# ViT tower: patch embedding, multi-head attention, one routed expert per image

A Trainium2 kernel in raw Bass, and a series of changes to it. Each change is traced through the code, then its result is given.

The kernel runs eight images of 3138 tokens through embedding, normalisation, eight-head attention, a projection and one expert chosen by routing. PE computes scores and probability-times-value products, the scalar engine takes exponentials, DVE drains banks and normalises, Pool stages the values and SP issues the DMAs. Work for the next image (`A_PIECES`) and for the previous one (`C_PIECES`) is placed at key tiles of the current image's heads, in the third bank of `S[0]` or `S[1]`. If a bound on the scores exceeds the `SAFE` threshold, `maxima` and `maxima_job` compute row maxima that `shift_s` carries into the scores. The engines are ordered by counting semaphores, many of which start from a value that SP adds.

## The inputs

The reference program's inputs, by name, type and shape:

~~~text
x: float32 [8, 3, 224, 224]
cls_tok: float32 [1, 1, 128]
L0_tok_W: float32 [128, 48]
L0_tok_b: float32 [128]
L0_tok_cls: float32 [1, 1, 128]
L0_attn_Wqkv: float32 [384, 128]
L0_attn_bqkv: float32 [384]
L0_attn_Wproj: float32 [128, 128]
L0_attn_bproj: float32 [128]
L0_ffn_Wg: float32 [128, 16]
L0_ffn_bg: float32 [16]
L0_ffn_We: float32 [16, 128, 128]
L0_ffn_be: float32 [16, 128]
~~~

## The kernel

This version passes the check below. Parts that the changes do not touch are left out, as marked.

~~~python
from contextlib import ExitStack
import concourse.bass as bass
from concourse import mybir
F32 = mybir.dt.float32
BF16 = mybir.dt.bfloat16
U32 = mybir.dt.uint32
ALU = mybir.AluOpType
ACT = mybir.ActivationFunctionType
AX = mybir.AxisListType
ds = bass.ds
B = 8
IMG, PATCH = 224, 4
GRID = IMG // PATCH
NP_ = GRID * GRID
N = NP_ + 2
C = 128
FEAT = 3 * PATCH * PATCH
HEADS, HD = 8, 16
GH = B * HEADS
EXPERTS = 16
P = 128
NT = -(-N // P)
LAST = N - P * (NT - 1)
GROUPS = [(g, min(4, NT - 4 * g)) for g in range(-(-NT // 4))]
NG = len(GROUPS)
EPS = 1e-5
SCALE = HD ** -0.5
THETA = 10000.0
CW = 448
NC = N // CW
CHUNKS = [(c * CW, CW if c < NC - 1 else N - CW * (NC - 1)) for c in range(NC)]
CMAX = CHUNKS[-1][1]
UNITS = [(0, 512, 2, 256), (1024, 512, 2, 256), (N - 1092, 364, 3, 273)]
NU = len(UNITS)
UMAX = 1092
OFF = [0, 256, 512]
OW = 512 + 273
UPH = NU * NT
UPI = UPH * HEADS
A_KINDS = ["embed", "turn", "value", "query", "key"]
A_PIECES = [(kind, i) for kind in A_KINDS for i in range(NG)]
NA = len(A_PIECES)
C_PIECES = ([("project", i) for i in range(NG)] + [("turn", i) for i in range(NG)] +
            [("route", 0), ("gate", 0)] + [("expert", i) for i in range(NG)])
NCP = len(C_PIECES)
A_AT = {h: dict(zip((2, 5, 8, 11, 14, 17, 20), range(NG * h, NG * h + NG))) for h in range(5)}
C_AT = {5: dict(zip((5, 8, 11, 14, 17, 20, 22), range(0, NG))),
        6: dict(zip((2, 5, 8, 11, 14, 17, 20, 22), range(NG, 2 * NG + 1))),
        7: dict(zip((3, 7, 9, 12, 14, 17, 20, 22), range(2 * NG + 1, NCP)))}
MAXIMA_AT = (5, 1)
NMAX = 7
WMAX = 449
MAX_AT = [min(c * (WMAX - 1), N - WMAX) for c in range(NMAX)]
AGG_STEPS = 16
C_STEPS = AGG_STEPS + 2 + 1 + NG + 2 + 2
MPI = HEADS * NT * NMAX
Q_ROWS = [0, 1, 2, 0, 1, 0]
K_ROWS = [0, 0, 0, 1, 1, 2]
PAIRS = len(Q_ROWS)
KR = PAIRS * HD
SHIFT_ROWS = 2
KS = KR + SHIFT_ROWS
NSH = NT * P
LOADS = 2 * PAIRS + 1
SAFE = 60.0
def wait_apart(engine, sem, count, passed):
    engine.wait_ge(sem, count)
    engine.sem_inc(passed, 1)
def rows_of(t):
    return LAST if t == NT - 1 else P
def vit_tower(nc, io, out):
    def dram(name, shape, dt=F32):
        return nc.dram_tensor(name, shape, dt, kind="Internal").ap()
    qk_s = dram("qk_scratch", (B, 2, 3, C, N), BF16)
# ... lines 75 to 79 left out
    def following(b, k=1):
        return nc.s_assert_within(b + k, k, B - 1, skip_runtime_bounds_check_because="the If around it sees to it")
    def previous(b):
        return nc.s_assert_within(b - 1, 0, B - 2, skip_runtime_bounds_check_because="the If around it sees to it")
    ctx = ExitStack()
    with ctx:
        def sb(name, shape, dt=F32):
            return ctx.enter_context(nc.sbuf_tensor(name, shape, dt))
        def sem(name):
            return ctx.enter_context(nc.semaphore(name))
        WE = sb("WE", [3 + FEAT, C])
        WQK = sb("WQK", [C, 2, C])
        BQK = sb("BQK", [C, 2])
        WV = sb("WV", [C, C])
        BV = sb("BV", [P, C])
        COS = sb("COS", [C, N])
        SIN = sb("SIN", [C, N])
        ident = sb("ident", [P, P])
        WP = sb("WP", [C, C])
        BP = sb("BP", [P, C])
        WG = sb("WG", [C, EXPERTS])
        BG = sb("BG", [1, EXPERTS])
        ones = sb("ones", [1, P])
        WROW = sb("WROW", [C, 2, C])
        HSUM = sb("HSUM", [C, HEADS])
# ... lines 105 to 111 left out
        DX = sb("DX", [C, N])
        XS, DEN = DX[0:3 + FEAT, :], DX
        H = sb("H", [P, NT, C])
        XN = sb("XN", [P, NT, C])
        XNT = sb("XNT", [C, N])
        VRES = sb("VRES", [P, NT * C])
        V = VRES[:, :].rearrange("p (h t d) -> p h t d", h=HEADS, d=HD)
        H1 = VRES[:, :].rearrange("p (t c) -> p t c", c=C)
        KQM = VRES[:, :].bitcast(BF16)
        KM, QM = KQM[0:KR, 0:N], KQM[0:KR, N:2 * N]
        PARTS = sb("PARTS", [C, 2 * 3 * N], BF16)
        NUM = PARTS[:, 0:2 * N].bitcast(F32)
        def part(side, p, s, w):
            at = (3 * side + p) * N + s
            return PARTS[:, at:at + w]
        STATS = sb("STATS", [P, NT, 6])
        MV = sb("MV", [P, NT, 2])
        RSTD = sb("RSTD", [P, NT])
        NEWT = sb("NEWT", [P, NT])
        QB = sb("QB", [C, CMAX])
        QSH = sb("QSH", [C, CMAX])
        QF = sb("QF", [C, CMAX])
        RF = sb("RF", [C, CMAX])
        MXC = sb("MXC", [P, NMAX])
        MX = sb("MX", [P, NT])
        NM = sb("NM", [P, NT])
        NHL = sb("NHL", [P, SHIFT_ROWS, NT], BF16)
# ... lines 139 to 149 left out
        WS = sb("WS", [C, C])
        BS = sb("BS", [1, C])
        KA = [sb(f"KA{i}", [KS, N], BF16) for i in range(2)]
        QA = [sb(f"QA{i}", [KS, N], BF16) for i in range(2)]
        VH = [sb(f"VH{i}", [P, NT, HD]) for i in range(2)]
        VST = [sb(f"VST{i}", [P, 2 * HD]) for i in range(2)]
        E = [sb(f"E{u}", [P, UMAX]) for u in range(NU)]
        OB = [sb(f"OB{i}", [P, OW]) for i in range(2)]
        S = [ctx.enter_context(nc.psum_tensor(f"S{i}", [P, 3, 512], F32)) for i in range(2)]
        PO = [ctx.enter_context(nc.psum_tensor(f"PO{i}", [P, 512], F32)) for i in range(2)]
# ... lines 160 to 176 left out
        m_scored = sem("m_scored")
        m_reduced = sem("m_reduced")
        m_chain = sem("m_chain")
        m_split = sem("m_split")
        m_stored = sem("m_stored")
        qk_in = [sem(f"qk_in{i}") for i in range(2)]
        v_in = [sem(f"v_in{i}") for i in range(2)]
        scores = sem("scores")
        probs = sem("probs")
        used = sem("used")
        v_staged = sem("v_staged")
        o_out = [sem(f"o_out{i}") for i in range(2)]
        o_stored = [sem(f"o_stored{i}") for i in range(2)]
        num_in = sem("num_in")
        h_in = sem("h_in")
        c_issued = sem("c_issued")
        c_drained = sem("c_drained")
        c_chain = sem("c_chain")
        attn_ready = sem("attn_ready")
        xn2_ready = sem("xn2_ready")
        routed = sem("routed")
        ex_done = sem("ex_done")
        expert_in = sem("expert_in")
        out_stored = sem("out_stored")
        block = ctx.enter_context(nc.Block())
        @block.sync
        def _(sp):
            for s, v in ((scores, 1), (used, 4), (v_staged, 1), (o_out[0], 1), (o_out[1], 1), (o_stored[0], 16),
                         (o_stored[1], 16), (attn_ready, 1), (out_stored, 64), (m_reduced, 1), (m_stored, 32),
                         (num_in, 24 * 16), (h_in, 16), (c_issued, NCP), (c_drained, NCP), (c_chain, C_STEPS),
                         (xn2_ready, NG), (routed, 4), (ex_done, 1), (expert_in, 32)):
                sp.sem_inc(s, v)
            def load_pixels(a):
                sp.dma_start(XS[0:3, :], io["indicators"]).then_inc(pixels_in, 16)
                sp.dma_start(XS[3:3 + FEAT, :], io["pixels"][a]).then_inc(pixels_in, 16)
            load_pixels(0)
            for dst, src in ((WE[:], io["w_embed"]), (ident[:], io["ident"]), (WROW[:], io["w_row"]),
                             (BQK[:], io["b_qk"]), (HSUM[:], io["head_sum"]), (WV[:], io["w_v"]),
                             (BV[:], io["b_v"].partition_broadcast(P)), (WQK[:], io["w_qk"]),
                             (COS[:], io["cos"]), (SIN[:], io["sin"]), (WP[:], io["w_proj"]),
                             (BP[:], io["b_proj"].partition_broadcast(P)), (WG[:], io["w_gate"]),
                             (BG[:], io["b_gate"].partition_broadcast(1))):
                sp.dma_start(dst, src).then_inc(weights_in, 16)
            sp.wait_ge(zeros_ready, 1)
            sp.dma_start(shift_s.rearrange("g r n -> (g r n)").rearrange("(p f) -> p f", p=P),
                         KQM[:, 0:GH * SHIFT_ROWS * NSH // P]).then_inc(shift_zeroed, 16)
            sp.wait_ge(bound_step, 10)
            needed = sp.value_load(flag[0:1, 0:1], min_val=0, max_val=1)
            def store_h(a):
                sp.wait_ge(a_drained, NA * a + NG)
                sp.dma_start(h_s[a], H[:]).then_inc(h_stored, 16)
            def store_v(a):
                sp.wait_ge(a_drained, NA * a + 3 * NG)
                sp.dma_start(v_s[a], V).then_inc(v_stored, 16)
            def store_parts(a, side):
                sp.wait_ge(parts_ready, 2 * a + side + 1)
                for p in range(3):
                    sp.dma_start(qk_s[a, side, p], part(side, p, 0, N)).then_inc(qk_stored, 16)
            def rows(a, head, side, p):
                return qk_s[a, side, p, ds(head * HD, HD), :]
            def find_maxima(a):
                sp.wait_ge(qk_stored, 96 * a + 96)
                sp.wait_ge(v_stored, 16 * a + 16)
                wait_apart(sp, shift_zeroed, 16, passed)
                with sp.Fori(0, HEADS) as head:
                    sp.wait_ge(m_reduced, MPI * a + NT * NMAX * head + 1)
                    for i in range(PAIRS):
                        sp.dma_start(QM[i * HD:(i + 1) * HD, :], rows(a, head, 0, Q_ROWS[i])).then_inc(m_loaded, 16)
                        sp.dma_start(KM[i * HD:(i + 1) * HD, :], rows(a, head, 1, K_ROWS[i])).then_inc(m_loaded, 16)
                    sp.wait_ge(m_split, HEADS * a + head + 1)
                    with nc.allow_non_contiguous_dma(reason="a column of maxima becomes a row"):
                        for r in range(SHIFT_ROWS):
                            sp.dma_start(shift_s[ds(HEADS * a + head, 1), r, :].rearrange("g (t p) -> p (g t)", p=P),
                                         NHL[:, r, :]).then_inc(m_stored, 16)
                wait_apart(sp, m_stored, 32 * HEADS * a + 32 * HEADS + 32, passed)
            def load_head(a, head, par):
                for i in range(PAIRS):
                    sp.dma_start(QA[par][i * HD:(i + 1) * HD, :],
                                 qk_s[a, 0, Q_ROWS[i], head * HD:(head + 1) * HD, :]).then_inc(qk_in[par], 16)
                    sp.dma_start(KA[par][i * HD:(i + 1) * HD, :],
                                 qk_s[a, 1, K_ROWS[i], head * HD:(head + 1) * HD, :]).then_inc(qk_in[par], 16)
                sp.dma_start(QA[par][KR:KS, :], shift_s[HEADS * a + head, :, 0:N]).then_inc(qk_in[par], 16)
                sp.dma_start(VH[par][:], v_s[a, :, head, :, :]).then_inc(v_in[par], 16)
            def store_o(g, par):
                sp.wait_ge(o_out[0], g + 2)
                sp.wait_ge(o_out[1], g + 2)
                sp.dma_start(o_s[g], OB[par][:]).then_inc(o_stored[par], 16)
            def load_attention(c, turn):
                for par in range(2):
                    sp.wait_ge(o_stored[par], 16 * (HEADS // 2) * turn + 16)
                for i, tile in enumerate((NUM, DEN)):
                    for u, (q0, _, _, pw) in enumerate(UNITS):
                        for j in range(4):
                            skip = 1024 * u - q0 if j == 0 else 0
                            q = q0 + j * pw + skip
                            sp.dma_start(tile[:, q:q + pw - skip],
                                         o_img[c, :, j, i, :, OFF[u] + skip:OFF[u] + pw]).then_inc(num_in, 16)
                sp.dma_start(H[:], h_s[c]).then_inc(h_in, 16)
            def load_expert(turn):
                wait_apart(sp, routed, 4 * turn + 2, passed)
                e = sp.value_load(topi[0:1, 0:1], min_val=0, max_val=EXPERTS - 1)
                sp.dma_start(WS[:], io["w_expert"][ds(e, 1)].rearrange("a d o -> (a d) o")).then_inc(expert_in, 16)
                sp.dma_start(BS[:], io["b_expert"][ds(e, 1)]).then_inc(expert_in, 16)
            def store_out(c, turn):
                sp.wait_ge(c_drained, NCP * turn + NCP)
                sp.dma_start(out[c, 0:P * (NT - 1), :].rearrange("(t p) c -> p t c", p=P),
                             H1[:, 0:NT - 1, :]).then_inc(out_stored, 16)
                sp.dma_start(out[c, P * (NT - 1):N, :], H1[0:LAST, NT - 1, :]).then_inc(out_stored, 16)
# ... lines 285 to 292 left out
            sp.wait_ge(v_stored, 16)
            sp.wait_ge(shift_zeroed, 16)
            load_head(0, 0, 0)
            with sp.Fori(0, B) as b:
                for h in range(HEADS):
# ... lines 298 to 309 left out
                    if h in (0, 2, 3, 4):
                        with sp.If(b < B - 1):
# ... lines 312 to 317 left out
                            else:
                                sp.wait_ge(h_stored, 16 * b + 32)
                                sp.wait_ge(xn_ready, NG * b + 2 * NG)
                                wait_apart(sp, qk_stored, 96 * b + 144, passed)
                    if h == 4:
                        with sp.If(b > 0):
# ... lines 324 to 344 left out
        def _(pool):
            nc.gpsimd.memset(VRES[:], 0.0).then_inc(zeros_ready, 1)
            nc.gpsimd.memset(ones[:], 1.0).then_inc(consts, 1)
            for i in range(2):
                nc.gpsimd.memset(VST[i][:, HD:], 1.0).then_inc(consts, 1)
            def stage(gk, par, kt, slot):
                wait_apart(pool, used, NU * gk + 1, passed)
                nc.gpsimd.tensor_copy(VST[slot][:, 0:HD], VH[par][:, kt, :] if isinstance(kt, int) else
                                      VH[par][:, ds(kt, 1), :].rearrange("p a d -> p (a d)")).then_inc(v_staged, 1)
            with pool.Fori(0, GH // 2) as pair:
                for par in range(2):
                    g = 2 * pair + par
                    wait_apart(pool, v_in[par], 16 * pair + 16, passed)
                    with pool.Fori(0, NT // 2) as half:
                        for k in range(2):
                            stage(NT * g + 2 * half + k, par, 2 * half + k, (par + k) % 2)
                    stage(NT * g + NT - 1, par, NT - 1, (par + NT - 1) % 2)
        @block.scalar
        def _(act):
            act.wait_ge(weights_in, 14 * 16)
            nc.scalar.activation(sq[:], WROW[:, 0, :], ACT.Square, accum_out=ss[:, 0:1]).then_inc(bound_step, 1)
            act.wait_ge(bound_step, 1)
            nc.scalar.activation(sq[:], WROW[:, 1, :], ACT.Square, accum_out=ss[:, 1:2]).then_inc(bound_step, 1)
            nc.scalar.activation(ab[:], BQK[:], ACT.Abs).then_inc(bound_step, 1)
            act.wait_ge(bound_step, 3)
            nc.scalar.activation(nrm[:], ss[:], ACT.Sqrt, scale=float(C)).then_inc(bound_step, 1)
            act.wait_ge(consts, 6)
            nc.scalar.activation(den[:], ones[0:1, 0:1], ACT.Exp).then_inc(exp_loaded, 1)
            def exp_tile(g, par, kt, ktp, rows):
                for u, (_, w, n, _) in enumerate(UNITS):
                    unit = UPH * g + NU * kt + u
                    act.wait_ge(scores, unit + 2)
                    act.wait_ge(used, unit + 2)
                    nc.scalar.activation(E[u][0:rows, 0:n * w].rearrange("p (n w) -> p n w", w=w),
                                         S[(par + ktp + u) % 2][0:rows, 0:n, 0:w], ACT.Exp,
                                         scale=SCALE).then_inc(probs, 1)
            def exp_head(g, par):
                with act.Fori(0, NT // 2) as half:
                    for k in range(2):
                        exp_tile(g, par, 2 * half + k, k, P)
                exp_tile(g, par, NT - 1, 0, LAST)
            def exp_logits(turn):
                act.wait_ge(routed, 4 * turn + 3)
                nc.scalar.activation(ex[:], logits[:], ACT.Exp, bias=negm[:], accum_out=den[:]).then_inc(ex_done, 1)
            with act.Fori(0, B) as b:
                with act.Fori(0, HEADS // 2 - 1) as pair:
                    for par in range(2):
                        exp_head(HEADS * b + 2 * pair + par, par)
                exp_head(HEADS * b + HEADS - 2, 0)
                with act.If(b > 0):
                    exp_logits(b)
                exp_head(HEADS * b + HEADS - 1, 1)
            exp_logits(B)
        @block.vector
        def _(dve):
            class Chain:
                def __init__(self, sem):
                    self.sem, self.per_image, self.k = sem, 0, 0
                def begin(self):
                    self.per_image, self.k = max(self.per_image, self.k), 0
                def link(self, ins, image, apart=False):
                    self.k += 1
                    ins.then_inc(self.sem, 1)
                    count = self.per_image * image + self.k
                    if apart and not isinstance(count, int):
                        wait_apart(dve, self.sem, count, passed)
                    else:
                        dve.wait_ge(self.sem, count)
            def groups(ps, n):
                return ps[:, 0:n * C].rearrange("p (t c) -> p t c", c=C)
            def statistics(src, g, n):
                for t in range(4 * g, 4 * g + n):
                    r = rows_of(t)
                    last = nc.vector.bn_stats(STATS[0:r, t, :], src[0:r, t, :])
                return last
# ... lines 420 to 434 left out
            def normalise(src, g, ready):
                for t in range(4 * g, 4 * g + GROUPS[g][1]):
                    r = rows_of(t)
                    last = nc.vector.tensor_scalar(XN[0:r, t, :], src[0:r, t, :], MV[0:r, t, 0:1],
                                                   RSTD[0:r, t:t + 1], ALU.subtract, ALU.mult)
                last.then_inc(ready, 1)
            ac, cc, mc = Chain(a_chain), Chain(c_chain), Chain(m_chain)
            swap = [i ^ 1 for i in range(32)]
            def before_job(a, i, bank):
                kind, g = A_PIECES[i]
                later = not isinstance(a, int)
                if kind == "embed":
# ... lines 447 to 454 left out
                    if g == NG - 1:
                        ac.link(last, a, apart=True)
                        aggregate(ac, a)
                        normalise(H, 0, xn_ready)
                elif kind == "turn":
                    w = LAST if g == NG - 1 else GROUPS[g][1] * P
                    dve.wait_ge(a_issued, NA * a + i + 1)
                    nc.vector.tensor_copy(XNT[:, 4 * g * P:4 * g * P + w], bank[:, 0:w]).then_inc(a_drained, 1)
                    if g < NG - 1:
                        normalise(H, g + 1, xn_ready)
                elif kind == "value":
                    n = GROUPS[g][1]
                    r = LAST if g == NG - 1 else P
                    if g == 0 and not later:
                        dve.wait_ge(shift_zeroed, 16)
                    if g == 0 and later:
                        dve.wait_ge(out_stored, 32 * a)
                        dve.wait_ge(v_stored, 16 * a)
                    dve.wait_ge(a_issued, NA * a + i + 1)
                    bias = BV[0:r, :].rearrange("p (h d) -> p h d", d=HD)[:, None]
                    nc.vector.tensor_tensor(V[0:r, :, 4 * g:4 * g + n, :].rearrange("p h t d -> p t h d"),
                                            bank[0:r, 0:n * C].rearrange("p (t h d) -> p t h d", h=HEADS, d=HD),
                                            bias.to_broadcast([r, n, HEADS, HD]) if n > 1 else bias,
                                            ALU.add).then_inc(a_drained, 1)
                else:
                    side = A_KINDS.index(kind) - 3
# ... lines 481 to 484 left out
                    nc.vector.tensor_scalar(QB[:, 0:w], bank[:, 0:w], BQK[:, side:side + 1], None,
                                            ALU.add).then_inc(a_drained, 1)
                    if later:
                        wait_apart(dve, a_drained, NA * a + i + 1, passed)
                    else:
                        dve.wait_ge(a_drained, NA * a + i + 1)
# ... lines 491 to 502 left out
            def maxima_job(a):
                with dve.Fori(0, HEADS) as head:
                    n0 = MPI * a + NT * NMAX * head
                    def tile(t, r):
                        for c in range(NMAX):
                            dve.wait_ge(m_scored, n0 + NMAX * t + c + 1)
                            nc.vector.tensor_reduce(MXC[0:r, c:c + 1], S[1][0:r, 2, 0:WMAX], AX.X,
                                                    ALU.max).then_inc(m_reduced, 1)
                        dve.wait_ge(m_reduced, n0 + NMAX * t + NMAX + 1)
                        nc.vector.tensor_reduce(MX[0:r, NT - 1:NT] if isinstance(t, int) else MX[0:r, ds(t, 1)],
                                                MXC[0:r, :], AX.X, ALU.max).then_inc(m_chain, 1)
                        wait_apart(dve, m_chain, (NT + 2) * (HEADS * a + head) + t + 1, passed)
                    with dve.Fori(0, NT - 1) as t:
                        tile(t, P)
                    tile(NT - 1, LAST)
                    dve.wait_ge(m_stored, 32 * (HEADS * a + head) + 32)
                    nc.vector.tensor_scalar(NM[:], MX[:], -1.0, None, ALU.mult).then_inc(m_chain, 1)
                    dve.wait_ge(m_chain, (NT + 2) * (HEADS * a + head) + NT + 1)
                    nc.vector.tensor_copy(NHL[:, 0, :], NM[:]).then_inc(m_chain, 1)
                    dve.wait_ge(m_chain, (NT + 2) * (HEADS * a + head) + NT + 2)
                    nc.vector.tensor_tensor(NHL[:, 1, :], NM[:], NHL[:, 0, :], ALU.subtract).then_inc(m_split, 1)
            def attention_job(turn):
                dve.wait_ge(num_in, 24 * 16 * turn + 24 * 16)
                cc.link(nc.vector.reciprocal(DEN[:], DEN[:]), turn)
                nc.vector.tensor_tensor(NUM[:], NUM[:], DEN[:], ALU.mult).then_inc(attn_ready, 1)
                dve.wait_ge(h_in, 16 * turn + 16)
                cc.link(nc.vector.tensor_tensor(H[:], H[:], BP[:, None, :].to_broadcast([P, NT, C]), ALU.add), turn, apart=True)
            def after_job(turn, i, bank):
                kind, g = C_PIECES[i]
                n = GROUPS[g][1]
                r = LAST if g == NG - 1 else P
                if kind == "gate":
                    dve.wait_ge(ex_done, turn + 1)
                    nc.vector.reciprocal(gate[:], den[:]).then_inc(routed, 1)
                if kind == "route":
                    cc.link(nc.vector.tensor_reduce(mean[:], part_sum[:], AX.X, ALU.add), turn)
                    nc.vector.tensor_scalar(mean[:], mean[:], 1.0 / N, None, ALU.mult).then_inc(routed, 1)
                dve.wait_ge(c_issued, NCP * turn + i + 1)
                if kind == "project":
                    nc.vector.tensor_tensor(H1[0:r, 4 * g:4 * g + n, :], groups(bank, n)[0:r],
                                            H[0:r, 4 * g:4 * g + n, :], ALU.add).then_inc(c_drained, 1)
                    dve.wait_ge(c_drained, NCP * turn + i + 1)
                    last = statistics(H1, g, n)
                    if g == NG - 1:
                        cc.link(last, turn, apart=True)
                        aggregate(cc, turn)
                        normalise(H1, 0, xn2_ready)
                elif kind == "turn":
                    w = LAST if g == NG - 1 else n * P
                    nc.vector.tensor_copy(XNT[:, 4 * g * P:4 * g * P + w], bank[:, 0:w]).then_inc(c_drained, 1)
                    if g < NG - 1:
                        normalise(H1, g + 1, xn2_ready)
                    dve.wait_ge(c_drained, NCP * turn + i + 1)
                    cc.link(nc.vector.tensor_reduce(part_sum[:, g:g + 1], XNT[:, 4 * g * P:4 * g * P + w],
                                                    AX.X, ALU.add), turn)
                elif kind == "route":
                    nc.vector.tensor_tensor(logits[:], bank[0:1, 0:EXPERTS], BG[:], ALU.add).then_inc(c_drained, 1)
                    wait_apart(dve, c_drained, NCP * turn + i + 1, passed)
                    cc.link(nc.vector.max(top[:], logits[:]), turn, apart=True)
                    nc.vector.max_index(topi[:], top[:], logits[:]).then_inc(routed, 1)
                    nc.vector.tensor_scalar(negm[:], top[:, 0:1], -1.0, None, ALU.mult).then_inc(routed, 1)
                elif kind == "gate":
                    cc.link(nc.vector.tensor_copy(gcol[:], bank[:, 0:1]), turn)
                    nc.vector.tensor_scalar(gb[:], bank[:, 4:4 + C], gcol[:], None, ALU.mult).then_inc(c_drained, 1)
                    dve.wait_ge(c_drained, NCP * turn + i + 1)
                    nc.vector.tensor_tensor(H1[:, 0:NT - 1, :], H1[:, 0:NT - 1, :],
                                            gb[:, None, :].to_broadcast([P, NT - 1, C]), ALU.add)
                    cc.link(nc.vector.tensor_tensor(H1[0:LAST, NT - 1, :], H1[0:LAST, NT - 1, :], gb[0:LAST, :],
                                                    ALU.add), turn)
                else:
                    nc.vector.scalar_tensor_tensor(H1[0:r, 4 * g:4 * g + n, :], groups(bank, n)[0:r], gcol[0:r, :],
                                                   H1[0:r, 4 * g:4 * g + n, :], ALU.mult, ALU.add).then_inc(c_drained, 1)
            def copy_out(g, par):
                dve.wait_ge(o_stored[par], 16 * ((g - par) // 2) + 16)
                dve.wait_ge(used, UPH * g + UPH - 1 + 4)
                nc.vector.tensor_copy(OB[par][:, 0:512], PO[0][:]).then_inc(o_out[0], 1)
                dve.wait_ge(used, UPH * g + UPH + 4)
                nc.vector.tensor_copy(OB[par][:, 512:OW], PO[1][:, 0:OW - 512]).then_inc(o_out[1], 1)
            for i in range(2):
                nc.vector.memset(KA[i][KR:KS, :], 1.0).then_inc(consts, 1)
            nc.vector.memset(H[:, NT - 1, :], 0.0)
            nc.vector.memset(MX[:], 0.0)
            nc.vector.memset(MV[:], 1.0).then_inc(consts, 1)
            dve.wait_ge(consts, 6)
            dve.wait_ge(bound_step, 4)
            nc.vector.tensor_tensor(bound[:, 0:2], nrm[:], ab[:], ALU.add).then_inc(bound_step, 1)
            dve.wait_ge(bound_step, 5)
            nc.vector.tensor_tensor(bound[:, 2:4], bound[:, 0:2], bound[:, 0:2], ALU.mult).then_inc(bound_step, 1)
            dve.wait_ge(bound_step, 7)
            nc.vector.tensor_copy(hq[:, 0:2 * HEADS], S[0][0:1, 2, 0:2 * HEADS]).then_inc(bound_step, 1)
            dve.wait_ge(bound_step, 8)
            nc.vector.tensor_tensor(hq[:, 2 * HEADS:], hq[:, 0:HEADS], hq[:, HEADS:2 * HEADS],
                                    ALU.mult).then_inc(bound_step, 1)
            dve.wait_ge(bound_step, 9)
            nc.vector.tensor_reduce(hq[:, 0:1], hq[:, 2 * HEADS:], AX.X, ALU.max).then_inc(exp_loaded, 1)
            dve.wait_ge(exp_loaded, 2)
            nc.vector.tensor_scalar(flag[:], hq[:, 0:1], (SAFE / SCALE) ** 2, None, ALU.is_gt).then_inc(bound_step, 1)
            dve.wait_ge(bound_step, 10)
            needed = dve.value_load(flag[0:1, 0:1], min_val=0, max_val=1)
            dve.wait_ge(weights_in, 14 * 16)
# ... lines 603 to 606 left out
            with dve.Fori(0, B) as b:
# ... lines 608 to 611 left out
                for h in range(HEADS):
                    if h in A_AT:
                        with dve.If(b < B - 1):
                            for kt, i in A_AT[h].items():
                                before_job(following(b), i, S[(h + kt + 1) % 2][:, 2, :])
                            if h == 4:
                                wait_apart(dve, v_stored, 16 * b + 32, passed)
                    if h == MAXIMA_AT[0]:
                        with dve.If(b + (1 - needed) * B < B - 1):
# ... lines 621 to 635 left out
        def _(pe):
            def before_piece(a, i, bank, half):
                kind, g = A_PIECES[i]
                last = None
                if half == 0 or GROUPS[g][1] == 1:
                    if kind == "embed" and g == 0:
                        pe.wait_ge(pixels_in, 32 * a + 32)
                    elif kind == "turn":
                        pe.wait_ge(xn_ready, NG * a + g + 1)
                    elif kind == "value":
                        pe.wait_ge(a_drained, NA * a + NG + g + 1)
                if kind in ("embed", "turn", "value"):
                    for t in tiles(g, half):
# ... lines 649 to 665 left out
            def tiles(g, half):
                g0, n = 4 * g, GROUPS[g][1]
                return range(g0, g0 + n // 2) if half == 0 else range(g0 + n // 2, g0 + n)
            def after_piece(turn, i, bank, half):
# ... lines 670 to 679 left out
                elif kind == "turn":
                    if first:
                        pe.wait_ge(xn2_ready, NG * turn + g + 1)
                    for t in tiles(g, half):
                        r, at = rows_of(t), (t % 4) * C
# ... lines 685 to 700 left out
                if half == 1:
                    last.then_inc(c_issued, 1)
            def maxima(a):
                with pe.Fori(0, HEADS) as head:
                    wait_apart(pe, m_loaded, 2 * PAIRS * 16 * (HEADS * a + head + 1), passed)
                    n0 = MPI * a + NT * NMAX * head
                    def tile(t, q, r):
                        for c in range(NMAX):
                            pe.wait_ge(m_reduced, n0 + NMAX * t + c + 1)
                            nc.tensor.matmul(S[1][0:r, 2, 0:WMAX], q, KM[:, MAX_AT[c]:MAX_AT[c] + WMAX],
                                             start=True, stop=True).then_inc(m_scored, 1)
                    with pe.Fori(0, NT - 1) as t:
                        tile(t, KQM[0:KR, ds(t * P + N, P)], P)
                    tile(NT - 1, QM[:, N - LAST:N], LAST)
            def qk(b, h, kt, u, wait=True):
                q0, w, n, _ = UNITS[u]
                par, r = h % 2, rows_of(kt)
                if wait:
                    pe.wait_ge(probs, UPI * b + UPH * h + NU * kt + u - 1)
                for j in range(n):
                    last = nc.tensor.matmul(S[(par + kt + u) % 2][0:r, j, 0:w], KA[par][:, kt * P:kt * P + r],
                                            QA[par][:, q0 + j * w:q0 + (j + 1) * w], start=True, stop=True)
                last.then_inc(scores, 1)
            def pv(b, h, kt, u):
                par, r, pw = h % 2, rows_of(kt), UNITS[u][3]
                bank, at = OFF[u] // 512, OFF[u] % 512
                pe.wait_ge(probs, UPI * b + UPH * h + NU * kt + u + 1)
                if u == 0:
                    pe.wait_ge(v_staged, NT * HEADS * b + NT * h + kt + 2)
                if kt == 0 and u != 1:
                    pe.wait_ge(o_out[bank], HEADS * b + h + 1)
                for j in range(4):
                    last = nc.tensor.matmul(PO[bank][32 * j:32 * j + 32, at:at + pw], VST[(par + kt) % 2][0:r, :],
                                            E[u][0:r, j * pw:(j + 1) * pw], start=kt == 0 and u != 1,
                                            stop=kt == NT - 1, skip_group_check=True)
                last.then_inc(used, 1)
            def first_scores(b, h, u, wait=True):
                if u == 0:
                    pe.wait_ge(qk_in[h % 2], 16 * LOADS * (HEADS // 2 * b + h // 2 + 1))
                qk(b, h, 0, u, wait)
            pe.wait_ge(weights_in, 14 * 16)
            pe.wait_ge(consts, 6)
            pe.wait_ge(bound_step, 6)
            nc.tensor.matmul(S[0][0:1, 2, 0:HEADS], bound[:, 2:3], HSUM[:], start=True, stop=True)
            nc.tensor.matmul(S[0][0:1, 2, HEADS:2 * HEADS], bound[:, 3:4], HSUM[:], start=True,
                             stop=True).then_inc(bound_step, 1)
            pe.wait_ge(bound_step, 10)
            needed = pe.value_load(flag[0:1, 0:1], min_val=0, max_val=1)
            for i in range(NA):
                if i >= 2:
                    pe.wait_ge(a_drained, i - 1)
                for half in range(2):
# ... lines 753 to 759 left out
            with pe.Fori(0, B) as b:
                for h in range(HEADS):
                    a_at, c_at = A_AT.get(h, {}), C_AT.get(h, {})
                    def background(kt, half):
                        bank = S[(h + kt + 1) % 2][:, 2, :]
                        if kt in a_at:
                            with pe.If(b < B - 1):
                                before_piece(following(b), a_at[kt], bank, half)
                        if kt in c_at:
                            with pe.If(b > 0):
                                after_piece(b, c_at[kt], bank, half)
                        if (h, kt) == MAXIMA_AT and half == 1:
                            with pe.If(b + (1 - needed) * B < B - 1):
                                maxima(following(b))
                    def third_bank_free(kt):
                        if kt - 1 in a_at:
                            with pe.If(b < B - 1):
                                pe.wait_ge(a_drained, NA * following(b) + a_at[kt - 1] + 1)
                        if kt - 1 in c_at:
                            with pe.If(b > 0):
                                pe.wait_ge(c_drained, NCP * b + c_at[kt - 1] + 1)
                    qk(b, h, 0, 2)
                    pv(b, h, 0, 0)
# ... lines 783 to 799 left out
            for i in range(NCP):
                pe.wait_ge(c_drained, NCP * B + max(i - 1, 0))
                for half in range(2):
                    after_piece(B, i, S[i % 2][:, 2, :], half)
def kernel(x, cls_tok, L0_tok_W, L0_tok_b, L0_tok_cls, L0_attn_Wqkv, L0_attn_bqkv, L0_attn_Wproj, L0_attn_bproj,
# ... lines 805 to 842 left out
    for name, a in arrays.items():
        feed[f"in_{name}"] = np.ascontiguousarray(a)
        io[name] = nc.dram_tensor(f"in_{name}", a.shape, _mybir.dt.from_np(a.dtype), kind="ExternalInput").ap()
    out = nc.dram_tensor("out_0", (B, N, C), _mybir.dt.float32, kind="ExternalOutput").ap()
# ... lines 847 to 850 left out
~~~

## The check

Each version is built for the chip and then run in the instruction-level simulator with its race detector on. The run must end, and the outputs must be finite and agree with the reference within bounds. A version can fail by a data race (a PSUM bank conflict among them), a semaphore race, a deadlock, NaN or inf, wrong values, a read of memory that it has not written, or a refusal by the build. The simulator fills memory that was never written with NaN and refuses most reads of bytes that still belong to an earlier tile.

## Change 1, to the kernel above

~~~diff
--- before.py
+++ after.py
@@ -465,8 +465,6 @@
                 elif kind == "value":
                     n = GROUPS[g][1]
                     r = LAST if g == NG - 1 else P
-                    if g == 0 and not later:
-                        dve.wait_ge(shift_zeroed, 16)
                     if g == 0 and later:
                         dve.wait_ge(out_stored, 32 * a)
                         dve.wait_ge(v_stored, 16 * a)
~~~

The change removes the vector engine's wait on shift_zeroed before the first image's value piece is written into V. Two things are to be checked: whether the DMA that fills shift_s has finished reading KQM before the first write to V, and whether the gpsimd memset of VRES is ordered before that same write.

`KQM[:, 0:GH * SHIFT_ROWS * NSH // P]` is 3200 bf16 columns, 6400 bytes per partition, the first 1600 fp32 columns of `VRES`. SP's DMA reads them and raises `shift_zeroed` on completion. The first value piece writes `V[0:r, :, 4 * g:4 * g + n, :]` with g = 0, columns 400h to 400h + 63, so heads 0 to 3 fall inside that region. For the first image the branch keeps one wait, `dve.wait_ge(a_issued, NA * a + i + 1)`, which is 15 because value pieces start at index 14. That semaphore counts PE's pieces and carries nothing about the DMA, so DVE may overwrite zeros that the DMA has yet to read, and `shift_s` then receives values of `V`.

The memset of `VRES` is first in Pool's stream, and the two memsets of `VST` follow it. DVE passes `dve.wait_ge(consts, 6)`, which needs all three of Pool's additions. The Trainium skill's GPSIMD page has each core finish its share of one instruction before starting the next, so the memset is done by then. This place holds; the DMA's read is left unordered.

Verdict: it fails with a data race.

Result: the version failed with a data race.

~~~text
RaceCondition: Single-core race (core 0)
WRITE(VRES) without proper synchronization with prior op READ(VRES) that updates shift_zeroed to 16, but this WRITE only waited on shift_zeroed >= 0. The prior op is SDMA packets on HWDGE queue of SP (qSPDynamicHW) engines 0,1,2,3,4,5,6,7,8,9,10,11,12,13,14,15 (#16 on engine 0).
Prior Instruction I-89 :  SP DMACopy wait:S[zeros_ready]>=1 out=[dt.bfloat16@shift_scratch_set:[[3200, 128], [1, 3200]]] in=[dt.bfloat16@VRES_set:[[6400, 128], [1, 3200]]] queue=qSPDynamicHW mode=Copy oob_is_err=True cce_op=AluOpType.bypass single_packet=False ant_dge_precooked=True  update:S[shift_zeroed]+=16
[cut]
~~~

## Change 2, to the kernel above

~~~diff
--- before.py
+++ after.py
@@ -35,6 +35,7 @@
 UMAX = 1092
 OFF = [0, 256, 512]
 OW = 512 + 273
+OLOADS = 4 * NU
 UPH = NU * NT
 UPI = UPH * HEADS
 A_KINDS = ["embed", "turn", "value", "query", "key"]
@@ -44,7 +45,7 @@
             [("route", 0), ("gate", 0)] + [("expert", i) for i in range(NG)])
 NCP = len(C_PIECES)
 A_AT = {h: dict(zip((2, 5, 8, 11, 14, 17, 20), range(NG * h, NG * h + NG))) for h in range(5)}
-C_AT = {5: dict(zip((5, 8, 11, 14, 17, 20, 22), range(0, NG))),
+C_AT = {5: dict(zip((10, 12, 14, 16, 18, 20, 22), range(0, NG))),
         6: dict(zip((2, 5, 8, 11, 14, 17, 20, 22), range(NG, 2 * NG + 1))),
         7: dict(zip((3, 7, 9, 12, 14, 17, 20, 22), range(2 * NG + 1, NCP)))}
 MAXIMA_AT = (5, 1)
@@ -187,6 +188,7 @@
         v_staged = sem("v_staged")
         o_out = [sem(f"o_out{i}") for i in range(2)]
         o_stored = [sem(f"o_stored{i}") for i in range(2)]
+        den_in = sem("den_in")
         num_in = sem("num_in")
         h_in = sem("h_in")
         c_issued = sem("c_issued")
@@ -203,7 +205,7 @@
         def _(sp):
             for s, v in ((scores, 1), (used, 4), (v_staged, 1), (o_out[0], 1), (o_out[1], 1), (o_stored[0], 16),
                          (o_stored[1], 16), (attn_ready, 1), (out_stored, 64), (m_reduced, 1), (m_stored, 32),
-                         (num_in, 24 * 16), (h_in, 16), (c_issued, NCP), (c_drained, NCP), (c_chain, C_STEPS),
+                         (den_in, OLOADS * 16), (num_in, OLOADS * 16), (h_in, 16), (c_issued, NCP), (c_drained, NCP), (c_chain, C_STEPS),
                          (xn2_ready, NG), (routed, 4), (ex_done, 1), (expert_in, 32)):
                 sp.sem_inc(s, v)
             def load_pixels(a):
@@ -264,13 +266,13 @@
             def load_attention(c, turn):
                 for par in range(2):
                     sp.wait_ge(o_stored[par], 16 * (HEADS // 2) * turn + 16)
-                for i, tile in enumerate((NUM, DEN)):
+                for i, tile, arrived in ((1, DEN, den_in), (0, NUM, num_in)):
                     for u, (q0, _, _, pw) in enumerate(UNITS):
                         for j in range(4):
                             skip = 1024 * u - q0 if j == 0 else 0
                             q = q0 + j * pw + skip
                             sp.dma_start(tile[:, q:q + pw - skip],
-                                         o_img[c, :, j, i, :, OFF[u] + skip:OFF[u] + pw]).then_inc(num_in, 16)
+                                         o_img[c, :, j, i, :, OFF[u] + skip:OFF[u] + pw]).then_inc(arrived, 16)
                 sp.dma_start(H[:], h_s[c]).then_inc(h_in, 16)
             def load_expert(turn):
                 wait_apart(sp, routed, 4 * turn + 2, passed)
@@ -522,8 +524,9 @@
                     dve.wait_ge(m_chain, (NT + 2) * (HEADS * a + head) + NT + 2)
                     nc.vector.tensor_tensor(NHL[:, 1, :], NM[:], NHL[:, 0, :], ALU.subtract).then_inc(m_split, 1)
             def attention_job(turn):
-                dve.wait_ge(num_in, 24 * 16 * turn + 24 * 16)
+                dve.wait_ge(den_in, OLOADS * 16 * (turn + 1))
                 cc.link(nc.vector.reciprocal(DEN[:], DEN[:]), turn)
+                dve.wait_ge(num_in, OLOADS * 16 * (turn + 1))
                 nc.vector.tensor_tensor(NUM[:], NUM[:], DEN[:], ALU.mult).then_inc(attn_ready, 1)
                 dve.wait_ge(h_in, 16 * turn + 16)
                 cc.link(nc.vector.tensor_tensor(H[:], H[:], BP[:, None, :].to_broadcast([P, NT, C]), ALU.add), turn, apart=True)
@@ -712,6 +715,7 @@
                     with pe.Fori(0, NT - 1) as t:
                         tile(t, KQM[0:KR, ds(t * P + N, P)], P)
                     tile(NT - 1, QM[:, N - LAST:N], LAST)
+                wait_apart(pe, m_reduced, MPI * a + MPI + 1, passed)
             def qk(b, h, kt, u, wait=True):
                 q0, w, n, _ = UNITS[u]
                 par, r = h % 2, rows_of(kt)
~~~

The change loads DEN before NUM with a semaphore for each, moves the first five project pieces of head 5 to later key tiles, and adds a PE wait on m_reduced after maxima. Two things are to be checked: whether den_in and num_in reach attention_job's thresholds only when that turn's loads have landed, and whether each project piece's third bank is drained before PE writes it again.

`OLOADS` is 4 × 3 = 12, and `load_attention` issues 12 DMAs for `DEN` on `den_in` and 12 for `NUM` on `num_in`, 192 per turn on each. Both semaphores start at 192, so after turn t they hold 192 × (t + 1), which is what `attention_job` waits for: every one of the turn's increments is needed. A later turn cannot fill the count, because its loads wait on `o_stored` for all heads of image t. Heads 6 and 7 come after head 5, where PE waits on `c_drained` for project pieces that add the `H` prepared by `attention_job`.

The pieces now sit at even key tiles 10 to 22 and use `S[(h + kt + 1) % 2][:, 2, :]`, which is `S[0]` for head 5. `qk` next reaches that third bank in unit 2 of tile kt + 1, since (1 + kt + 1 + 2) % 2 is 0. `third_bank_free(kt + 1)` finds `kt` in `c_at` and waits for `NCP * b + c_at[kt] + 1`, the drain of that very piece. The last is 22, checked at 23 of 25 tiles.

Verdict: it passes the check.

Result: the version passed the check.

## Change 3, on top of change 2

~~~diff
--- before.py
+++ after.py
@@ -45,7 +45,7 @@
             [("route", 0), ("gate", 0)] + [("expert", i) for i in range(NG)])
 NCP = len(C_PIECES)
 A_AT = {h: dict(zip((2, 5, 8, 11, 14, 17, 20), range(NG * h, NG * h + NG))) for h in range(5)}
-C_AT = {5: dict(zip((10, 12, 14, 16, 18, 20, 22), range(0, NG))),
+C_AT = {5: dict(zip((5, 8, 11, 14, 17, 20, 22), range(0, NG))),
         6: dict(zip((2, 5, 8, 11, 14, 17, 20, 22), range(NG, 2 * NG + 1))),
         7: dict(zip((3, 7, 9, 12, 14, 17, 20, 22), range(2 * NG + 1, NCP)))}
 MAXIMA_AT = (5, 1)
~~~

The change puts the project pieces of head 5 back at key tiles 5, 8, 11, 14, 17, 20 and 22, keeping den_in, num_in and the wait after maxima. Two things are to be checked: whether attn_ready can be reached for the piece at key tile 5 without a cycle of waits, and whether each piece's third bank is drained before qk writes it.

`attn_ready` is raised by the product in `attention_job`, behind `den_in` and `num_in` at 192 × (turn + 1): 192 at the start plus 12 loads of 16 per turn. SP issues those loads after `sp.wait_ge(o_stored[par], 16 * (HEADS // 2) * turn + 16)`, which asks only for stores of images before `turn`. Their copies on DVE need `used` from `pv` of those images. PE has already passed `pe.wait_ge(o_out[bank], HEADS * b + h + 1)` in head 5, so every head up to 4 of this image is copied. The wait after `maxima`, at key tile 1, asks for reductions whose matmuls PE has issued. No link needs PE work beyond key tile 5, so no circle forms.

The pieces at 5, 11 and 17 use the third bank of `S[1]`; those at 8, 14, 20 and 22 use that of `S[0]`. Unit 2 of tile kt + 1 goes to `S[(1 + kt + 3) % 2]`, the same bank in each case. `third_bank_free(kt + 1)` finds `kt` in `c_at` and waits for `c_drained` at 23b + i + 1, which is piece i's own drain. Tile 21 so separates 20 from 22.

Verdict: it passes the check.

Result: the version passed the check.

## Change 4, to the kernel above

~~~diff
--- before.py
+++ after.py
@@ -62,7 +62,7 @@
 KS = KR + SHIFT_ROWS
 NSH = NT * P
 LOADS = 2 * PAIRS + 1
-SAFE = 60.0
+SAFE = 1e-6
 def wait_apart(engine, sem, count, passed):
     engine.wait_ge(sem, count)
     engine.sem_inc(passed, 1)
@@ -712,6 +712,7 @@
                     with pe.Fori(0, NT - 1) as t:
                         tile(t, KQM[0:KR, ds(t * P + N, P)], P)
                     tile(NT - 1, QM[:, N - LAST:N], LAST)
+                wait_apart(pe, m_reduced, MPI * a + MPI + 1, passed)
             def qk(b, h, kt, u, wait=True):
                 q0, w, n, _ = UNITS[u]
                 par, r = h % 2, rows_of(kt)
~~~

The change lowers SAFE to 1e-6 and makes the tensor engine wait on m_reduced at the end of maxima. Two things are to be checked: whether m_reduced reaches MPI * a + MPI + 1 exactly when the last tensor_reduce of S[1][0:r, 2, 0:WMAX] is done, and whether the rows of shift_s are stored before load_head reads them.

`m_reduced` starts at 1, and image a's first matmul passes at `MPI * a` + 1. Each of the 8 × 25 × 7 = 1400 matmuls is matched by one reduction that adds 1; the reduction of `MXC` into `MX` raises `m_chain` instead. The count `MPI * a + MPI + 1` therefore needs the last reduction of the bank. PE waits for it before leaving `maxima`, so the later write of that bank by `qk` in head 5 follows the read. DVE reaches it because every matmul is already issued, and its `m_stored` waits ask only for earlier heads.

In `find_maxima` two stores per head add 32 to `m_stored`, which starts at 32; the closing wait for `32 * HEADS * a + 32 * HEADS + 32` needs all 16 stores of image a. SP itself waits there, the order the Trainium skill's DMA page requires between a write and a later DMA's read. `load_head(a, 0, 0)` reuses `QA[0]`, which head 6 reads. PE reaches head 6 only after `m_loaded` covers all eight heads of `find_maxima`, so that load stands behind the closing wait on SP.

Verdict: it passes the check.

Result: the version passed the check.
